# A change to a kernel

A Trainium2 kernel in raw Bass. Each change is traced through the code before it is run; then its result is given, and at the end why.

## The inputs

From the reference program:

~~~python
kernel_name = 'mk_seq_preln_d1_jaxref_r4_4bebd8'
~~~

The reference program's inputs, by name, type and shape:

~~~text
L0_attn_x: float32 [4, 2048, 256]
L0_attn_Wq: float32 [256, 128]
L0_attn_bq: float32 [128]
L0_attn_Wk: float32 [256, 128]
L0_attn_bk: float32 [128]
L0_attn_Wv: float32 [256, 128]
L0_attn_bv: float32 [128]
L0_attn_Wa: float32 [256, 1]
L0_attn_ba: float32 [1]
L0_attn_Wb: float32 [256, 1]
L0_attn_bb: float32 [1]
L0_attn_Wg: float32 [256, 128]
L0_attn_bg: float32 [128]
L0_attn_Wo: float32 [128, 256]
L0_attn_bo: float32 [256]
L0_ffn_gamma_x: float32 [256]
L0_ffn_gamma_slot: float32 [256]
L0_ffn_slot_embeds: float32 [8, 128, 256]
L0_ffn_w1: float32 [256, 1024]
L0_ffn_w2: float32 [1024, 256]
~~~

## The kernel

This version passes the check below. Parts that the changes do not touch are left out, as marked.

~~~python
import math
from contextlib import ExitStack
import concourse.bass as bass
import numpy as np
from concourse import mybir
F32 = mybir.dt.float32
F16 = mybir.dt.float16
ALU = mybir.AluOpType
ACT = mybir.ActivationFunctionType
AX = mybir.AxisListType
P = 128
B = 4
T = 2048
D = 256
C = 128
KD = D // P
# ... lines 17 to 21 left out
E_SLOTS = 1024
HID = 4 * D
NS = E_SLOTS // P
NT = T // P
HS = E_SLOTS // 2
QS = HS // P
NF = HID // P
XW = D + 1
# ... lines 30 to 36 left out
NLV = len(LEVELS)
# ... lines 38 to 44 left out
C_ID, C_BLOCK, C_MASK = 0, P, 2 * P
# ... lines 46 to 55 left out
def attention(nc, block, sem, early, io, x1_dram, X_dram, M_dram, ident_m, ident16, seT, w1s, w2s, XT0, L, cmax, rmax):
    lg_ps, L_ok, cm_ok, rm_ok = early
    with ExitStack() as ctx:
        def sb(name, shape, dt=F32):
            return ctx.enter_context(nc.sbuf_tensor(name, shape, dt))
        def two(name, shape, dt=F32):
            return [sb(f"{name}_{q}_", shape, dt) for q in range(2)]
        taken = [0, 0]
        def room_of_L(z, words):
            flat = L[:, z].rearrange("p t n -> p (t n)")
            at = taken[z]
# ... lines 67 to 70 left out
        ident = const[:, C_ID:C_ID + P]
# ... lines 72 to 137 left out
        slots_g = room_of_L(1, NS * D).rearrange("p (e d) -> p e d", e=NS)
        sp_h, sp_l = [room_of_L(1, NS * D // 2).bitcast(F16).rearrange("p (e d) -> p e d", e=NS) for n in range(2)]
# ... lines 140 to 147 left out
        w1_g = slots_g[:, :, :].rearrange("p e d -> p (e d)").rearrange("p (k n) -> p k n", k=KD)
# ... lines 149 to 151 left out
        def side(ap, l, right):
            return ap.rearrange("p (m two h) -> p m two h", two=2, h=1 << l)[:, :, right, :]
# ... lines 154 to 157 left out
        consts_in, cols_in, pool_consts, dve_consts = (
            sem("consts_in"), sem("cols_in"), sem("pool_consts"), sem("dve_consts"))
        x_in = [sem(f"x_in{q}") for q in range(2)]
        (stats_ok, mv_ok, rstd_a, rstd_ok, shift_ok, xn_ok, xnT_ps, xhT_ok, xlT_ok, kv_ps, kv_ok, kn_ok,
         krn_a, krn_ok, kh_ok, ab_ok, q_ps, q_ok, gate_ps, gate_ok, alpha_ps, db_ok, gam_ok, gbc_ok, kT_ps, kT_ok,
         kk_ps, M_ok, kTg_ok, qTg_ok, khd_ok, moff_ok, xres_ok) = map(sem, (
             "stats_ok mv_ok rstd_a rstd_ok shift_ok xn_ok xnT_ps xhT_ok xlT_ok kv_ps kv_ok kn_ok "
             "krn_a krn_ok kh_ok ab_ok q_ps q_ok gate_ps gate_ok alpha_ps db_ok gam_ok gbc_ok kT_ps kT_ok "
             "kk_ps M_ok kTg_ok qTg_ok khd_ok moff_ok xres_ok").split())
# ... lines 167 to 180 stand in the diff
            for i in range(-4, 0):
                step(i, i % 2)
            with eng.Fori(0, looped) as j:
# ... lines 184 to 191 left out
        def value(eng, v):
            return v if isinstance(v, int) else eng.snap(eng.to_reg(v))
# ... lines 194 to 198 left out
        def _(sp):
# ... lines 200 to 215 left out
            def store_x1(c):
                sp.wait_ge(x1_ok, c + 2)
                sp.dma_start(x1_dram[:, bass.ds(c * P, P), :].rearrange("b p d -> p b d"), x1[:, :, :])\
                    .then_inc(x1_out, 16)
            def store_high(c):
                n = value(sp, c + 1)
                sp.wait_ge(consts_in, N_CONSTS)
                sp.wait_ge(Xh_ok, n)
                sp.dma_start(X_dram[0, :, bass.ds(c * P, P), :].rearrange("b p d -> p b d"), Xh[:, :, :])\
                    .then_inc(X_out, 16)
            def store_low(c):
                n = value(sp, c + 2)
                sp.wait_ge(consts_in, N_CONSTS)
                sp.wait_ge(Xl_ok, n)
                sp.dma_start(X_dram[1, :, bass.ds(c * P, P), :].rearrange("b p d -> p b d"), Xl[:, :, :])\
                    .then_inc(X_out, 16)
            def load_XT0(first, past):
                sp.wait_ge(X_out, 32 * past + 32)
                if first > 0:
                    sp.wait_ge(XT0_in, 32 * XT0_PARTS.index(first) + 32)
                for s in range(2):
                    sp.dma_start_transpose(XT0[:, s * KD:(s + 1) * KD, first * P:past * P],
                                           X_dram[s, 0, first * P:past * P, :]).then_inc(XT0_in, 16)
            load_first(0)
            sp.dma_start(const[:, C_ID:C_ID + P], io["const"][:, C_ID:C_ID + P]).then_inc(ident_in, 16)
# ... lines 241 to 255 left out
                (w1_in, io["L0_ffn_w1"].rearrange("(k p) n -> p k n", p=P)),
                (w2_in, io["L0_ffn_w2"].rearrange("(f p) n -> p f n", p=P)),
            ):
# ... lines 259 to 265 stand in the diff
                if live(i):
                    store_high(i)
                if live(i + 1):
# ... lines 269 to 276 left out
        @block.gpsimd
        def _(pool):
# ... lines 279 to 288 left out
            def norm(c):
# ... lines 290 to 294 left out
                pool.tensor_tensor(shift[:, :], pool_zeros[:, :], mv[:, :, 0], ALU.subtract).then_inc(rstd_a, 1)
# ... lines 296 to 299 left out
            def residual(c, q):
                pool.wait_ge(x_in[q], x_arrived(c, q))
                if isinstance(c, int) and c == 0:
                    pool.wait_ge(consts_in, N_CONSTS)
                if later(c, 2):
                    pool.wait_ge(x1_ok, c)
                pool.tensor_tensor(xres[q][:, :, :], x[q][:, :, :], over_batches(bo[:, :], D), ALU.add)\
                    .then_inc(xres_ok, 1)
# ... lines 308 to 330 left out
            def cut(c, q, n):
                pool.wait_ge(M_ok, c + 1)
                at = C_MASK + n * P
# ... lines 334 to 342 left out
            def output_norm(c):
                n = c + 1
                pool.wait_ge(var2_ok, n)
                pool.tensor_tensor(rvar[:, :], var2[:, :], neg_half[:, :], ALU.pow)
                pool.tensor_tensor(shift2[:, :], pool_zeros[:, :], mv2[:, :, 0], ALU.subtract).then_inc(shift2_a, 1)
                pool.wait_ge(shift2_a, n)
                pool.tensor_tensor(shift2[:, :], shift2[:, :], rvar[:, :], ALU.mult).then_inc(shift2_ok, 1)
# ... lines 350 to 377 left out
        def _(dve):
# ... lines 379 to 445 left out
            def column(c, s):
# ... lines 447 to 453 left out
                dve.tensor_tensor(Zc[:, :, s + 1:], old, tmp[:, :, s + 1:], ALU.subtract).then_inc(col_ok, 1)
            def columns_done(c):
# ... lines 456 to 458 left out
                dve.sem_inc(base_ok, 1)
            def doubling(c, q, n):
                dve.wait_ge(Z_ps, NLV * c + n + 1)
                if n < NCUT:
                    l = CUTS[n]
                    Zr = side(Z[q][:, :, :].rearrange("p b t -> p (b t)"), l, 1)
                    dve.tensor_tensor(Zr, Zr, packed(bank[3][:, 0:B * HP], l), ALU.subtract).then_inc(Z_ok, 1)
                else:
                    Zr = Z[q][0:HP, :, HP:]
                    dve.tensor_tensor(Zr, Zr, bank[3][0:HP, 0:B * HP].rearrange("p (b t) -> p b t", b=B),
                                      ALU.subtract).then_inc(Z_ok, 1)
            def right_side(c, q):
                dve.wait_ge(kr_ps, c + 1)
                dve.tensor_tensor(X0[:, :, :], kvab[q][:, :, C:2 * C], by_batch[0], ALU.subtract).then_inc(X0_ok, 1)
# ... lines 473 to 479 left out
            def weights(c, q):
                dve.wait_ge(sc_ps, c + 1)
                dve.tensor_tensor(PT[:, :, :], by_batch[1], gamb[q][:, :, :], ALU.mult).then_inc(PT_ok, 1)
# ... lines 483 to 485 left out
            def residual(c, q):
                dve.wait_ge(xres_ok, c + 1)
                dve.wait_ge(x1_out, 16 * c + 16)
                if later(c, 1):
                    dve.wait_ge(xf_ok, c)
                for h in range(2):
                    hs = slice(2 * h, 2 * h + 2)
                    dve.wait_ge(y_ps, 2 * c + h + 1)
                    last = dve.tensor_tensor(x1[:, hs, :], xres[q][:, hs, :],
                                             bank[h][:, :].rearrange("p (b d) -> p b d", b=2), ALU.add)
                last.then_inc(x1_ok, 1)
            def statistics(c, h):
# ... lines 498 to 503 left out
                if h == 1:
                    last.then_inc(stats2_ok, 1)
            def moments(c):
                n = value(dve, c + 1)
                dve.wait_ge(dve_consts, 1)
                dve.wait_ge(stats2_ok, n)
                for b in range(B):
                    last = dve.bn_aggr(mv2[:, b, :], stats2[:, b, :])
                last.then_inc(mv2_ok, 1)
                dve.wait_ge(mv2_ok, n)
                dve.scalar_tensor_tensor(guard[:, :], mv2[:, :, 1], RMS_GUARD, rms_eps[:, :], ALU.mult, ALU.add)\
                    .then_inc(guard_ok, 1)
            def variance(c):
                dve.wait_ge(guard_ok, c + 1)
                dve.tensor_tensor(var2[:, :], mv2[:, :, 1], guard[:, :], ALU.max).then_inc(var2_ok, 1)
            def low_part(c):
                dve.wait_ge(Xh_ok, c + 1)
                dve.tensor_tensor(Xl[:, :, :], xf[:, :, :], Xh[:, :, :], ALU.subtract).then_inc(Xl_ok, 1)
            def mixture_weights(step):
                if step == 1:
                    dve.wait_ge(mix_in, N_MIX)
                    dve.scalar_tensor_tensor(gxs[:, :], gx[:, :], math.sqrt(D), gs[:, :], ALU.mult, ALU.mult)\
                        .then_inc(gxs_ok, 1)
# ... lines 527 to 544 stand in the diff
                dve.wait_ge(gxs_ok, 1)
# ... lines 546 to 558 stand in the diff
                dve.tensor_copy(ident16[:, :], ident)
                dve.tensor_copy(Zc[:, :, 0:1], over_batches(const[:, C_EYE:C_EYE + 1], 1))
                dve.tensor_copy(ident_m[:, :], ident).then_inc(dve_consts, 1)
                for w, w2 in ((wkv, wkv2), (wqg, wqg2)):
                    dve.tensor_scalar(w2[0][:, :, :], w[:, :, :], WSCALE, None, ALU.mult).then_inc(dve_consts, 1)
                for n, (w, w2) in enumerate(((wkv, wkv2), (wqg, wqg2))):
                    dve.wait_ge(dve_consts, 3 + n)
                    dve.scalar_tensor_tensor(w2[1][:, :, :], w[:, :, :], WSCALE, w2[0][:, :, :],
                                             ALU.mult, ALU.subtract).then_inc(dve_consts, 1)
            def step(i, q):
                r = 1 - q
                at = i if isinstance(i, int) else None
# ... lines 571 to 652 left out
            def early_maxima(t):
                if t == 0:
                    dve.memset(cmax[:, :], -3.0e38).then_inc(cm_ok, 1)
                dve.wait_ge(L_ok[t % 2], t // 2 + 3)
                dve.wait_ge(cm_ok, t + 1)
                dve.tensor_tensor(cmax[:, 0:HS], cmax[:, 0:HS], L[:, 0, t, :], ALU.max).then_inc(cm_ok, 1)
# ... lines 659 to 663 left out
        def _(act):
# ... lines 665 to 779 left out
            def step(i, q):
                r = 1 - q
                at = i if isinstance(i, int) else None
# ... lines 783 to 839 left out
        def _(pe):
# ... lines 841 to 843 left out
            def turn_x(c, h):
# ... lines 845 to 847 left out
                for k in range(KD):
                    for b in range(2):
                        at = (k * 2 + b) * P
# ... lines 851 to 918 left out
            def doubling(c, q, n):
                done = value(pe, NLV * c + n + 1)
                pe.wait_ge(pool_consts, 1)
                pe.wait_ge(P1T_ok, done)
# ... lines 923 to 972 left out
            def outputs(c, last_one):
# ... lines 974 to 976 left out
                for h in range(2):
                    for b in range(2):
                        last = pe.matmul(bank[h][:, b * D:(b + 1) * D], OT[:, 2 * h + b, :], wo[:, :],
# ... lines 980 to 986 stand in the diff
                        pe.wait_ge(seT_ok, e - 2)
                    half16 = bank[5 + e % 3][:, 0:256].bitcast(F16)
                    for s, part in enumerate((sp_h, sp_l)):
                        for k in range(KD):
                            at = (s * KD + k) * P
                            last = pe.transpose(half16[:, at:at + P], part[:, e, k * P:(k + 1) * P], ident16[:, :])
                    last.then_inc(seT_ps, 1)
            def step(i, q):
                r = 1 - q
                at = i if isinstance(i, int) else None
# ... lines 997 to 1058 left out
            def early_logits(t):
                if t == 0:
                    pe.wait_ge(seT_ok, NS)
                    pe.wait_ge(XT0_in, 32)
                if t in XT0_PARTS:
                    pe.wait_ge(XT0_in, 32 * XT0_PARTS.index(t) + 64)
                pe.wait_ge(L_ok[t % 2], t // 2 + 1)
                c = 0
                for k in range(KD):
                    for sx, ss in PARTS3:
                        last = pe.matmul(bank[4 + t % 4][:, :], XT0[:, sx * KD + k, t * P:(t + 1) * P],
                                         seT[:, ss, k, 0:HS], start=(c == 0), stop=(c == 3 * KD - 1))
                        c += 1
                last.then_inc(lg_ps[t % 2], 1)
            steps(pe, step)
# ... lines 1074 to 1080 stand in the diff
        return v if isinstance(v, int) else eng.snap(eng.to_reg(v))
    with ExitStack() as ctx:
        def sb(name, shape, dt=F32):
            return ctx.enter_context(nc.sbuf_tensor("m_" + name, shape, dt))
        def two(name, shape, dt=F32):
            return [sb(f"{name}{p}", shape, dt) for p in range(2)]
        def sem(name):
            return ctx.enter_context(nc.semaphore("m_" + name))
        def sems(name):
            return [sem(f"{name}{p}") for p in range(2)]
        zero = sb("zero", [P, 1])
        X = sb("X", [P, 2, NT, XS], F16)
        table = sb("table", [P, 2])
        rmin = sb("rmin", [P, NT])
        nrm = sb("nrm", [P, NT])
        mcol = sb("mcol", [P, NS])
        Mb = sb("Mb", [P, E_SLOTS])
# ... lines 1098 to 1105 stand in the diff
        sTl = sb("sTl", [P, KD, HS], F16)
        hf = E
        hh = sb("hh", [P, NF, HS], F16)
# ... lines 1109 to 1122 stand in the diff
        acc = [[wide[2 * v + q // 2][:, 512 * (q % 2):512 * (q % 2) + XW] for q in range(QS)] for v in range(2)]
        sT_bank = wide[0]
        up = [wide[1][:, 512 * p:512 * p + HS] for p in range(2)]
        down = [wide[2][:, 512 * p:512 * p + D] for p in range(2)]
        co = [wide[3][:, 512 * p:512 * p + XW] for p in range(2)]
        pc = sem("pool_consts")
        X_in, XT_in, A_dve, cT_ps, mc_ok, Mb_ps, Mb_ok = map(sem, (
            "X_in XT_in A_dve cT_ps mc_ok Mb_ps Mb_ok").split())
# ... lines 1131 to 1140 stand in the diff
                sp.sem_inc(o_out[p], 16)
            def load_XT(b):
                for s in range(2):
                    sp.dma_start_transpose(XT[:, s * KD:(s + 1) * KD, :],
                                           X_dram[s, bass.ds(b, 1), :, :].rearrange("b t d -> (b t) d"))\
                        .then_inc(XT_in, 16)
            def load_X(b):
                sp.wait_ge(pc, 1)
                with sp.Fori(0, NT) as j:
                    for s in range(2):
# ... lines 1151 to 1167 stand in the diff
                sp.wait_ge(cT_ps, 2 * b + 2)
                load_XT(b + 1)
                done = value(sp, (2 * b + 2) * HB + 2)
                sp.wait_ge(pc, 1)
                sp.wait_ge(B_ps[1], done)
# ... lines 1173 to 1175 left out
            for p in range(2):
                sp.wait_ge(o_out[p], 16 * B * HB + 16)
        @block.gpsimd
        def _(pool):
            pool.wait_ge(X_out, 32 * NCH + 32)
            pool.wait_ge(x1_out, 16 * NCH + 16)
# ... lines 1182 to 1185 left out
            pool.memset(Ph[:, :, D:], WSCALE)
            pool.memset(Pl[:, :, D:], 0.0).then_inc(pc, 1)
        @block.vector
        def _(dve):
            for p in range(2):
# ... lines 1191 to 1197 stand in the diff
            def maxima(b, z, g, t):
                nb, tile, half_at = b + 1, 4 * g + t, slice(z * HS, (z + 1) * HS)
                dve.wait_ge(L_ok[t % 2], (2 * b + z) * HB + 2 * g + t // 2 + 3)
                dve.wait_ge(cm_ok, 2 * NT * b + nb + z * NT + tile)
                dve.tensor_tensor(cmax[:, half_at], cmax[:, half_at], L[:, z, bass.ds(tile, 1), :]
                                  .rearrange("q a n -> q (a n)"), ALU.max).then_inc(cm_ok, 1)
                dve.tensor_reduce(rmax[:, bass.ds(z * NT + tile, 1)], L[:, z, bass.ds(tile, 1), :]
                                  .rearrange("q a n -> q (a n)"), AX.X, ALU.max, negate=True)\
                    .then_inc(rm_ok, 1)
            def first_half(b):
                dve.memset(cmax[:, :], -3.0e38).then_inc(cm_ok, 1)
                with dve.Fori(0, NT // 4) as g:
                    for t in range(4):
                        maxima(b, 0, g, t)
            def batch(b):
# ... lines 1213 to 1217 left out
                def shifted(v, g, t):
                    p, s = t % 2, 2 * b + v
                    dve.wait_ge(E_ok[p], s * HB + 2 * g + t // 2 + 1)
                    dve.tensor_tensor(Dm[p][:, :],
                                      L[:, v, bass.ds(4 * g + t, 1), :]
                                      .rearrange("q a n -> q (a n)"),
                                      Mb[:, v * HS:(v + 1) * HS], ALU.subtract).then_inc(D_ok[p], 1)
                def low(v, g, t):
                    p, s = t % 2, 2 * b + v
                    dve.wait_ge(Eh_ok[p], s * HB + 2 * g + t // 2 + 1)
                    dve.tensor_tensor(El[t % 4][:, :], E[t % 4][:, :], Eh[t % 4][:, :], ALU.subtract)\
                        .then_inc(El_ok[p], 1)
                def slots_out(v, qs):
                    s = 2 * b + v
                    dve.wait_ge(B_ps[1], (s + 1) * HB + 2)
# ... lines 1233 to 1241 left out
                def slots_low(v):
                    dve.wait_ge(sTh_ok, 2 * b + v + 1)
                    dve.tensor_tensor(sTl[:, :, :].rearrange("q k n -> q (k n)"), sT_bank[:, :],
                                      sTh[:, :, :].rearrange("q k n -> q (k n)"), ALU.subtract).then_inc(sTl_ok, 1)
# ... lines 1246 to 1250 left out
                def processed_low(v):
                    for q in range(QS):
                        dve.wait_ge(Ph_ok[q % 2], (2 * b + v) * (QS // 2) + q // 2 + 1)
                        dve.tensor_tensor(Pl[:, v * QS + q, 0:D], down[q % 2], Ph[:, v * QS + q, 0:D],
                                          ALU.subtract).then_inc(Pl_ok[q % 2], 1)
# ... lines 1256 to 1270 left out
                for v in range(2):
# ... lines 1272 to 1285 left out
                    for t in range(4 * loops, NT):
# ... lines 1287 to 1291 left out
                        if v == 0 and t == NT - 2:
                            dve.wait_ge(rm_ok, 2 * NT * nb)
                            dve.tensor_tensor(rmin[:, :], rmax[:, 0:NT], rmax[:, NT:], ALU.min).then_inc(rmin_ok, 1)
                        if v == 0 and t == NT - 1:
                            dve.wait_ge(rmin_ok, nb)
# ... lines 1297 to 1330 stand in the diff
            batch(B - 1)
        @block.scalar
        def _(act):
            act.wait_ge(X_out, 32 * NCH + 32)
            act.wait_ge(x1_out, 16 * NCH + 16)
# ... lines 1336 to 1341 stand in the diff
                act.wait_ge(lg_ps[t % 2], n)
                act.copy(L[:, z, bass.ds(4 * g + t, 1), :].rearrange("q a n -> q (a n)"),
                         lg[t % 4]).then_inc(L_ok[t % 2], 1)
            def first_half(b):
                with act.Fori(0, NT // 4) as g:
                    for t in range(4):
                        logits_out(b, 0, g, t)
            def batch(b):
                nb = value(act, b + 1)
                def maxima_out(z):
                    act.wait_ge(Mb_ps, 2 * b + z + 1)
                    act.copy(Mb[:, z * HS:(z + 1) * HS], Mb_bank[z][:, 0:HS]).then_inc(Mb_ok, 1)
                def exps(v, g, t):
# ... lines 1355 to 1358 left out
                    act.activation(E[t % 4][:, :], Dm[p][:, :], ACT.Exp, bias=eshift[:, 0:1]).then_inc(E_ok[p], 1)
                def high_exps(v, g, t):
# ... lines 1361 to 1364 left out
                    act.copy(Eh[t % 4][:, :], E[t % 4][:, :]).then_inc(Eh_ok[p], 1)
                def slots_high(v):
                    act.wait_ge(sT_ps, 2 * b + v + 1)
                    act.copy(sTh[:, :, :].rearrange("q k n -> q (k n)"), sT_bank[:, :]).then_inc(sTh_ok, 1)
# ... lines 1369 to 1374 left out
                def hidden_high(v):
                    for p in range(2):
                        act.wait_ge(El_ok[p], (2 * b + 2) * HB + 2)
                    hidden(v, 0)
                    for f in range(NF):
                        if f + 1 < NF:
                            hidden(v, f + 1)
                        act.wait_ge(hf_ok[f % 2], (2 * b + v) * (NF // 2) + f // 2 + 1)
                        act.copy(hh[:, f, :], hf[f % 4][:, :]).then_inc(hh_ok[f % 2], 1)
                def processed_high(v):
# ... lines 1385 to 1400 stand in the diff
                maxima_out(0)
                with act.Fori(0, NT // 4 - 2) as g:
                    for t in range(4):
# ... lines 1404 to 1410 left out
                for v in range(2):
# ... lines 1412 to 1421 left out
                    with act.Fori(0, loops) as g:
# ... lines 1423 to 1426 left out
                        if t + 1 < NT:
                            exps(v, 0, t + 1)
                        high_exps(v, 0, t)
# ... lines 1430 to 1448 stand in the diff
            batch(B - 1)
        @block.tensor
        def _(pe):
            pe.wait_ge(pc, 1)
# ... lines 1453 to 1458 stand in the diff
                for k in range(KD):
                    for sx, ss in PARTS3:
                        last = pe.matmul(lg[t % 4], XT[:, sx * KD + k, bass.ds((4 * g + t) * P, P)],
                                         seT[:, ss, k, z * HS:(z + 1) * HS],
# ... lines 1463 to 1465 left out
            def first_half(b):
                pe.wait_ge(XT_in, 32 * b + 32)
                for t in range(4):
                    if t == 2:
                        for p in range(2):
                            pe.wait_ge(o_ok[p], HB * b + 1)
# ... lines 1472 to 1475 left out
            def batch(b):
                nb = value(pe, b + 1)
                def turn_maxima(z):
                    pe.wait_ge(cm_ok, 2 * NT * b + nb + (z + 1) * NT)
                    for e in range(QS):
                        at = z * HS + e * P
# ... lines 1482 to 1489 left out
                for t in range(4):
                    logits(b, 1, 0, t)
                    if t == 1:
                        for p in range(2):
                            pe.wait_ge(Tl_ok[p], HB * b + 1)
# ... lines 1495 to 1499 left out
                def dispatch(v, g, t, first=False):
                    p = t % 2
                    pe.wait_ge(El_ok[p], (2 * b + v) * HB + 2 * g + t // 2 + 3)
# ... lines 1503 to 1519 left out
                def hidden(v):
                    s = 2 * b + v
                    pe.wait_ge(sTl_ok, s + 1)
                    for f in range(NF):
# ... lines 1524 to 1526 left out
                        for k in range(KD):
                            for sw, ss in PARTS3:
                                last = pe.matmul(up[f % 2], w1s[:, sw, k, f * P:(f + 1) * P], sT[ss][:, k, :],
# ... lines 1530 to 1532 left out
                def processed(v):
                    s = 2 * b + v
                    for q in range(QS):
                        pe.wait_ge(Pl_ok[q % 2], s * (QS // 2) + q // 2 + 1)
                        c = 0
                        for f in range(NF):
                            if q == 0:
                                pe.wait_ge(hl_ok[f % 2], s * (NF // 2) + f // 2 + 3)
                            for sh, sw in PARTS3:
                                last = pe.matmul(down[q % 2], hT[sh][:, f, q * P:(q + 1) * P], w2s[:, sw, f, :],
# ... lines 1543 to 1565 stand in the diff
                pe.wait_ge(pc, 1)
                pe.wait_ge(X_in, arrived)
                pe.wait_ge(Mb_ok, 2 * b + 1)
# ... lines 1569 to 1571 left out
                with pe.Fori(0, NT // 4 - 2) as g:
# ... lines 1573 to 1592 left out
                turn(0, 0)
                processed(1)
                turn(0, 1)
                cut_to = value(pe, nb * QS + 1)
# ... lines 1597 to 1608 stand in the diff
            batch(B - 1)
def build(nc, io, out):
    with ExitStack() as ctx:
        x1_dram = nc.dram_tensor("x1_dram", (B, T, D), F32, kind="Internal").ap()
        M_dram = nc.dram_tensor("M_dram", (NBK, BS, B, BS), F32, kind="Internal").ap()
        X_dram = nc.dram_tensor("X_dram", (2, B, T, D), F16, kind="Internal").ap()
        def sb(name, shape, dt=F32):
            return ctx.enter_context(nc.sbuf_tensor(name, shape, dt))
        ident = sb("ident", [P, P])
        ident16 = sb("ident16", [P, P], F16)
        seT = sb("seT", [P, 2, KD, E_SLOTS], F16)
        w1s = sb("w1s", [P, 2, KD, HID], F16)
        w2s = sb("w2s", [P, 2, NF, D], F16)
        XT = sb("XT", [P, 2 * KD, T], F16)
        L = sb("L", [P, 2, NT, HS])
        cmax = sb("cmax", [P, E_SLOTS])
        rmax = sb("rmax", [P, 2 * NT])
        def sem(name):
            return ctx.enter_context(nc.semaphore("a_" + name))
# ... lines 1628 to 1634 stand in the diff
def kernel(**inputs):
    import numpy as _np
    import concourse.bacc as _bacc
# ... lines 1638 to 1649 left out
~~~

## The check

Each version is built for the chip and then run in the instruction-level simulator with its race detector on. The run must end, and the outputs must be finite and agree with the reference within bounds. A version can fail by a data race, a semaphore race, a deadlock, NaN or inf, wrong values, a read of memory that it has not written, or a refusal by the build. The simulator fills memory that was never written with NaN and refuses most reads of bytes that still belong to an earlier tile.

## Change 1, to the kernel above

~~~diff
--- before.py
+++ after.py
@@ -167,14 +167,14 @@
         (M_out, Mrep_in, tmp_ok, col_ok, base_ok, Z0_ok, ZT_ps, ZT_ok, P1T_ps, P1T_ok, Z_ps, Z_ok) = map(sem, (
             "M_out Mrep_in tmp_ok col_ok base_ok Z0_ok ZT_ps ZT_ok P1T_ps P1T_ok Z_ps Z_ok").split())
         (kr_ps, rt_ps, X0_ok, S_ok, U_ps, U_ok, UT_ps, UT_ok, R_ps, R_ok, sc_ps, PT_ok, OT_ps, OT_ok, y_ps, x1_ok,
-         x1_out, stats2_ok, mv2_ok, guard_ok, var2_ok, rvar_ok, shift2_a, shift2_ok, xf_ok, Xh_ok, Xl_ok,
+         x1_out, stats2_ok, mv2_ok, guard_ok, var2_ok, shift2_a, shift2_ok, xf_ok, Xh_ok, Xl_ok,
          X_out) = map(sem, (
              "kr_ps rt_ps X0_ok S_ok U_ps U_ok UT_ps UT_ok R_ps R_ok sc_ps PT_ok OT_ps OT_ok y_ps x1_ok "
-             "x1_out stats2_ok mv2_ok guard_ok var2_ok rvar_ok shift2_a shift2_ok xf_ok Xh_ok Xl_ok X_out").split())
-        (ident_in, XT0_in, mix_in, sq_ok, sn_g, srn_ok, gxs_ok, slg_ok, slh_ok, sll_ok,
-         w1g_ok, w1h_ok, w2h_ok, seT_ps, seT_ok) = map(sem, (
-             "ident_in XT0_in mix_in sq_ok sn_g srn_ok gxs_ok slg_ok slh_ok sll_ok "
-             "w1g_ok w1h_ok w2h_ok seT_ps seT_ok").split())
+             "x1_out stats2_ok mv2_ok guard_ok var2_ok shift2_a shift2_ok xf_ok Xh_ok Xl_ok X_out").split())
+        (ident_in, XT0_in, mix_in, sq_ok, sn_g, srn_ok, gxs_ok, slots_ok,
+         w1_ok, w2h_ok, seT_ps, seT_ok) = map(sem, (
+             "ident_in XT0_in mix_in sq_ok sn_g srn_ok gxs_ok slots_ok "
+             "w1_ok w2h_ok seT_ps seT_ok").split())
         N_CONSTS = 13 * 16
         N_MIX = 6 * 16
         def steps(eng, step, looped=NCH // 2 - 2):
@@ -259,7 +259,7 @@
                 sp.dma_start(dst, src, allow_slow_non_contiguous=True).then_inc(mix_in, 16)
             def step(i, q):
                 if isinstance(i, int) and i == NCH - 2:
-                    sp.wait_ge(sll_ok, 1)
+                    sp.wait_ge(slots_ok, 3)
                     load_XT0(0, XT0_PARTS[0])
                 if isinstance(i, int) and i == NCH - 1:
                     load_XT0(XT0_PARTS[0], XT0_PARTS[1])
@@ -527,18 +527,18 @@
                     for k in range(KD):
                         last = dve.tensor_scalar(w1_g[:, k, :], w1_in[:, k, :], gx_col[:, k:k + 1], WSCALE,
                                                  ALU.mult, ALU.mult)
-                    last.then_inc(w1g_ok, 1)
+                    last.then_inc(w1_ok, 1)
                 elif step == 2:
                     dve.tensor_scalar(w2s[:, 0, :, :], w2_in, WSCALE, None, ALU.mult).then_inc(w2h_ok, 1)
                 elif step == 3:
-                    dve.wait_ge(w1g_ok, 1)
-                    dve.tensor_copy(w1s[:, 0, :, :], w1_g).then_inc(w1h_ok, 1)
+                    dve.wait_ge(w1_ok, 1)
+                    dve.tensor_copy(w1s[:, 0, :, :], w1_g).then_inc(w1_ok, 1)
                 elif step == 4:
                     dve.wait_ge(w2h_ok, 1)
                     dve.scalar_tensor_tensor(w2s[:, 1, :, :], w2_in, WSCALE, w2s[:, 0, :, :],
                                              ALU.mult, ALU.subtract)
                 elif step == 5:
-                    dve.wait_ge(w1h_ok, 1)
+                    dve.wait_ge(w1_ok, 2)
                     dve.tensor_tensor(w1s[:, 1, :, :], w1_g, w1s[:, 0, :, :], ALU.subtract)
             def slots_scaled():
                 dve.wait_ge(srn_ok, 1)
@@ -546,13 +546,13 @@
                 for e in range(NS):
                     last = dve.scalar_tensor_tensor(slots_g[:, e, :], slots_in[:, e, :], srn[:, e:e + 1], gxs[:, :],
                                                     ALU.mult, ALU.mult)
-                last.then_inc(slg_ok, 1)
+                last.then_inc(slots_ok, 1)
             def slots_high():
-                dve.wait_ge(slg_ok, 1)
-                dve.tensor_copy(sp_h[:, :, :], slots_g[:, :, :]).then_inc(slh_ok, 1)
+                dve.wait_ge(slots_ok, 1)
+                dve.tensor_copy(sp_h[:, :, :], slots_g[:, :, :]).then_inc(slots_ok, 1)
             def slots_low():
-                dve.wait_ge(slh_ok, 1)
-                dve.tensor_tensor(sp_l[:, :, :], slots_g[:, :, :], sp_h[:, :, :], ALU.subtract).then_inc(sll_ok, 1)
+                dve.wait_ge(slots_ok, 2)
+                dve.tensor_tensor(sp_l[:, :, :], slots_g[:, :, :], sp_h[:, :, :], ALU.subtract).then_inc(slots_ok, 1)
             def prepare():
                 dve.wait_ge(consts_in, N_CONSTS)
                 dve.wait_ge(ident_in, 16)
@@ -980,7 +980,7 @@
                                          start=True, stop=True)
                     last.then_inc(y_ps, 1)
             def turn_slots(es):
-                pe.wait_ge(sll_ok, 1)
+                pe.wait_ge(slots_ok, 3)
                 pe.wait_ge(dve_consts, 2)
                 for e in es:
                     if e >= 3:
@@ -1074,7 +1074,7 @@
             for t in range(NT):
                 early_logits(t)
         return X_out, x1_out
-def moe(nc, block, early, handed, x1_dram, X_dram, ident, seT, w1s, w2s, XT, L, cmax, rmax, out):
+def moe(nc, block, early, handed, x1_dram, X_dram, ident, ident16, seT, w1s, w2s, XT, L, cmax, rmax, out):
     lg_ps, L_ok, cm_ok, rm_ok = early
     X_out, x1_out = handed
     def value(eng, v):
@@ -1098,8 +1098,10 @@
         eshift = sb("eshift", [P, 1])
         Dm = two("Dm", [P, HS])
         E = [sb(f"E{u}", [P, HS]) for u in range(4)]
-        Eh = [sb(f"Eh{u}", [P, HS], F16) for u in range(4)]
-        El = [sb(f"El{u}", [P, HS], F16) for u in range(4)]
+        Eh_room, El_room = sb("Eh", [P, 4 * HS], F16), sb("El", [P, 4 * HS], F16)
+        Eh = [Eh_room[:, u * HS:(u + 1) * HS] for u in range(4)]
+        El = [El_room[:, u * HS:(u + 1) * HS] for u in range(4)]
+        Wh = [Eh_room[:, 0:E_SLOTS], Eh_room[:, E_SLOTS:], El_room[:, 0:E_SLOTS], El_room[:, E_SLOTS:]]
         rden = sb("rden", [P, QS])
         sl = sb("sl", [P, QS, D])
         sTh = sb("sTh", [P, KD, HS], F16)
@@ -1109,14 +1111,14 @@
         hl = sb("hl", [P, NF, HS], F16)
         Ph = sb("Ph", [P, NS, XS], F16)
         Pl = sb("Pl", [P, NS, XS], F16)
-        Ec = two("Ec", [P, E_SLOTS])
-        Th = two("Th", [P, E_SLOTS], F16)
+        Wl = [sb(f"Wl{u}", [P, E_SLOTS], F16) for u in range(4)]
+        Th = [sb(f"Th{u}", [P, NS, P], F16) for u in range(4)]
         Tl = two("Tl", [P, E_SLOTS], F16)
         cden = two("cden", [P, 1])
         x1t = two("x1t", [P, D])
         o = two("o", [P, D])
         wide = [ctx.enter_context(nc.psum_tensor(f"m_wide{n}", [P, 1024], F32)) for n in range(4)]
-        tp = wide[0:2]
+        tp = [wide[p][:, 0:E_SLOTS // 2].bitcast(F16) for p in range(2)]
         lg = [wide[2 + u // 2][:, 512 * (u % 2):512 * (u % 2) + HS] for u in range(4)]
         cT_bank = wide[0::2]
         Mb_bank = wide[1::2]
@@ -1131,10 +1133,13 @@
         rmin_ok = sem("rmin_ok")
         rd_ok, sl_ok, sT_ps, sTh_ok, sTl_ok = map(sem, "rd_ok sl_ok sT_ps sTh_ok sTl_ok".split())
         (D_ok, E_ok, Eh_ok, El_ok, B_ps, up_ps, hf_ok, hh_ok, hl_ok, dn_ps, Ph_ok, Pl_ok,
-         Ec_ok, tp_ps, Th_ok, Tl_ok, co_ps, cd_ok, o_ok, o_out, x1_in) = [sems(x) for x in (
+         tp_ps, Tl_ok, co_ps, cd_ok, o_ok, o_out, x1_in) = [sems(x) for x in (
              "D_ok E_ok Eh_ok El_ok B_ps up_ps hf_ok hh_ok hl_ok dn_ps Ph_ok Pl_ok "
-             "Ec_ok tp_ps Th_ok Tl_ok co_ps cd_ok o_ok o_out x1_in").split()]
+             "tp_ps Tl_ok co_ps cd_ok o_ok o_out x1_in").split()]
         HB = NT // 2
+        QB = NT // 4
+        Ec_ok, Wh_ok, Wl_ok, turning = map(sem, "Ec_ok Wh_ok Wl_ok turning".split())
+        T_in = [sem(f"T_in{u}") for u in range(4)]
         @block.sync
         def _(sp):
             for p in range(2):
@@ -1151,17 +1156,45 @@
                         sp.dma_start(X[:, s, bass.ds(j, 1), 0:D].rearrange("q a d -> q (a d)"),
                                      X_dram[s, bass.ds(b, 1), bass.ds(j * P, P), :]
                                      .rearrange("b q d -> (b q) d")).then_inc(X_in, 16)
+            def turn(b, k, t):
+                m = value(sp, b * NT + 4 * k + t + 1)
+                n = value(sp, b * HB + 2 * k + t // 2 + 1)
+                sp.wait_ge(pc, 1)
+                sp.wait_ge(co_ps[t % 2], n)
+                sp.sem_inc(turning, 1)
+                sp.wait_ge(Wh_ok, m)
+                sp.sem_inc(turning, 1)
+                sp.dma_start_transpose(Th[t][:, :, :], Wh[t]).then_inc(T_in[t], 16)
+            def residual(b, k, t):
+                p, h = t % 2, 2 * k + t // 2
+                n = value(sp, b * HB + h + 1)
+                at = value(sp, h * 2 * P + p * P)
+                sp.wait_ge(pc, 1)
+                sp.wait_ge(o_ok[p], n)
+                sp.dma_start(x1t[p][:, :], x1_dram[bass.ds(b, 1), bass.ds(at, P), :]
+                             .rearrange("b q d -> (b q) d")).then_inc(x1_in[p], 16)
+            def result(b, k, t):
+                p, h = t % 2, 2 * k + t // 2
+                n = value(sp, b * HB + h + 2)
+                at = value(sp, h * 2 * P + p * P)
+                sp.wait_ge(pc, 1)
+                sp.wait_ge(o_ok[p], n)
+                sp.dma_start(out[bass.ds(b, 1), bass.ds(at, P), :]
+                             .rearrange("b q d -> (b q) d"), o[p][:, :]).then_inc(o_out[p], 16)
             def results(b):
-                with sp.Fori(0, HB) as h:
-                    n = value(sp, b * HB + h + 1)
-                    for p in range(2):
-                        sp.wait_ge(o_ok[p], n)
-                        sp.dma_start(x1t[p][:, :], x1_dram[bass.ds(b, 1), bass.ds(h * 2 * P + p * P, P), :]
-                                     .rearrange("b q d -> (b q) d")).then_inc(x1_in[p], 16)
-                    for p in range(2):
-                        sp.wait_ge(o_ok[p], n + 1)
-                        sp.dma_start(out[bass.ds(b, 1), bass.ds(h * 2 * P + p * P, P), :]
-                                     .rearrange("b q d -> (b q) d"), o[p][:, :]).then_inc(o_out[p], 16)
+                for t in range(4):
+                    turn(b, 0, t)
+                for t in range(2):
+                    residual(b, 0, t)
+                with sp.Fori(0, QB - 1) as k:
+                    for t in range(4):
+                        result(b, k, t)
+                        residual(b, k if t < 2 else k + 1, (t + 2) % 4)
+                        turn(b, k + 1, t)
+                for t in range(4):
+                    result(b, QB - 1, t)
+                    if t < 2:
+                        residual(b, QB - 1, t + 2)
             sp.sem_inc(XT_in, 32)
             load_X(0)
             with sp.Fori(0, B - 1) as b:
@@ -1191,7 +1224,6 @@
                 dve.sem_inc(El_ok[p], 2)
                 dve.sem_inc(hl_ok[p], 2)
                 dve.sem_inc(Pl_ok[p], 1)
-                dve.sem_inc(Tl_ok[p], 1)
                 dve.sem_inc(o_ok[p], 1)
             dve.wait_ge(X_out, 32 * NCH + 32)
             dve.wait_ge(x1_out, 16 * NCH + 16)
@@ -1297,34 +1329,42 @@
                             dve.tensor_scalar(nrm[:, :], rmin[:, :], ESHIFT, None, ALU.add).then_inc(A_dve, 1)
                         if v == 1 and t < 4 * loops + QS:
                             slots_out(0, [t - 4 * loops])
+                def split_weights(k, t):
+                    row = L[:, :, bass.ds(4 * k + t, 1), :].rearrange("q z a n -> q z (a n)")
+                    m, done = b * QB + k + 1, b * NT + 4 * k + t + 1
+                    dve.wait_ge(Ec_ok, done)
+                    dve.wait_ge(T_in[t], 16 * m)
+                    dve.tensor_copy(Wh[t].rearrange("q (z n) -> q z n", z=2), row).then_inc(Wh_ok, 1)
+                    dve.wait_ge(Wh_ok, done)
+                    dve.wait_ge(tp_ps[t % 2], b * HB + 2 * k + t // 2 + 1)
+                    dve.tensor_tensor(Wl[t][:, :].rearrange("q (z n) -> q z n", z=2), row,
+                                      Wh[t].rearrange("q (z n) -> q z n", z=2), ALU.subtract).then_inc(Wl_ok, 1)
                 slots_low(0)
                 slots_out(1, range(QS))
                 hidden_low(0)
                 slots_low(1)
                 processed_low(0)
+                split_weights(0, 0)
                 hidden_low(1)
-                def low_weights(h, p):
-                    n = b * HB + h + 1
-                    dve.wait_ge(Th_ok[p], n)
-                    dve.tensor_tensor(Tl[p][:, :], tp[p][:, :], Th[p][:, :], ALU.subtract).then_inc(Tl_ok[p], 1)
                 def finish(h, p):
                     n = b * HB + h + 1
-                    dve.wait_ge(co_ps[p], n)
+                    dve.wait_ge(co_ps[p], n + 1)
                     dve.reciprocal(cden[p][:, :], co[p][:, D:D + 1]).then_inc(cd_ok[p], 1)
                     dve.wait_ge(cd_ok[p], n)
                     dve.wait_ge(x1_in[p], 16 * n)
                     dve.wait_ge(o_out[p], 16 * n)
                     dve.scalar_tensor_tensor(o[p][:, :], co[p][:, 0:D], cden[p][:, 0:1], x1t[p][:, :],
                                              ALU.mult, ALU.add).then_inc(o_ok[p], 1)
-                low_weights(0, 0)
+                split_weights(0, 1)
                 processed_low(1)
-                low_weights(0, 1)
-                with dve.Fori(0, HB - 1) as h:
-                    for p in range(2):
-                        finish(h, p)
-                        low_weights(h + 1, p)
-                for p in range(2):
-                    finish(HB - 1, p)
+                for t in range(2, 4):
+                    split_weights(0, t)
+                with dve.Fori(0, QB - 1) as k:
+                    for t in range(4):
+                        finish(2 * k + t // 2, t % 2)
+                        split_weights(k + 1, t)
+                for t in range(4):
+                    finish(2 * (QB - 1) + t // 2, t % 2)
             with dve.Fori(0, B - 1) as b:
                 batch(b)
                 first_half(dve.snap(b + 1))
@@ -1336,6 +1376,7 @@
             act.wait_ge(pc, 1)
             for p in range(2):
                 act.sem_inc(E_ok[p], 1)
+                act.sem_inc(Tl_ok[p], 1)
             def logits_out(b, z, g, t):
                 n = value(act, (2 * b + z) * HB + 2 * g + t // 2 + 1)
                 act.wait_ge(pc, 1)
@@ -1385,16 +1426,14 @@
                     for q in range(QS):
                         act.wait_ge(dn_ps[q % 2], (2 * b + v) * (QS // 2) + q // 2 + 1)
                         act.copy(Ph[:, v * QS + q, 0:D], down[q % 2]).then_inc(Ph_ok[q % 2], 1)
-                def weights(h, p):
-                    n = value(act, b * HB + h + 1)
-                    act.wait_ge(pc, 1)
-                    act.wait_ge(tp_ps[p], n)
-                    act.activation(Ec[p][:, :].rearrange("q (z n) -> q z n", z=2), L[:, :, bass.ds(2 * h + p, 1), :].rearrange("q z a n -> q z (a n)"),
-                                   ACT.Exp, bias=nrm[:, bass.ds(2 * h + p, 1)]).then_inc(Ec_ok[p], 1)
-                def high(h, p):
-                    n = b * HB + h + 1
+                def weights(k, t):
+                    row = L[:, :, bass.ds(4 * k + t, 1), :].rearrange("q z a n -> q z (a n)")
+                    act.activation(row, row, ACT.Exp, bias=nrm[:, bass.ds(4 * k + t, 1)]).then_inc(Ec_ok, 1)
+                def low_turned(k, t):
+                    p, n = t % 2, b * HB + 2 * k + t // 2 + 1
                     act.wait_ge(tp_ps[p], n + 1)
-                    act.copy(Th[p][:, :], tp[p][:, :]).then_inc(Th_ok[p], 1)
+                    act.wait_ge(co_ps[p], n)
+                    act.copy(Tl[p][:, :], tp[p]).then_inc(Tl_ok[p], 1)
                 for t in range(4):
                     logits_out(b, 1, 0, t)
                 act.activation(table[:, 0:1], zero[:, :], ACT.Exp)
@@ -1430,19 +1469,23 @@
                 slots_high(0)
                 act.wait_ge(A_dve, nb)
                 weights(0, 0)
+                weights(0, 1)
                 hidden_high(0)
                 slots_high(1)
                 processed_high(0)
                 hidden_high(1)
-                high(0, 0)
+                low_turned(0, 0)
                 act.activation(table[:, 1:2], zero[:, :], ACT.Exp)
-                weights(0, 1)
+                weights(0, 2)
                 processed_high(1)
-                with act.Fori(0, HB - 1) as h:
-                    for p in range(2):
-                        weights(h + 1, p)
-                        high(h + p, 1 - p)
-                high(HB - 1, 1)
+                weights(0, 3)
+                low_turned(0, 1)
+                with act.Fori(0, QB - 1) as k:
+                    for t in range(4):
+                        weights(k + 1, t)
+                        low_turned(k + (t + 2) // 4, (t + 2) % 4)
+                for t in range(2, 4):
+                    low_turned(QB - 1, t)
             with act.Fori(0, B - 1) as b:
                 batch(b)
                 first_half(act.snap(b + 1))
@@ -1453,6 +1496,9 @@
             for p in range(2):
                 pe.sem_inc(B_ps[p], 2)
                 pe.sem_inc(tp_ps[p], 1)
+                pe.sem_inc(co_ps[p], 1)
+            for u in range(4):
+                pe.sem_inc(T_in[u], 16)
             def logits(b, z, g, t):
                 pe.wait_ge(L_ok[t % 2], (2 * b + z) * HB + 2 * g + t // 2 + 1)
                 c = 0
@@ -1543,23 +1589,23 @@
                                                  start=(c == 0), stop=(c == 3 * NF - 1))
                                 c += 1
                         last.then_inc(dn_ps[q % 2], 1)
-                def turn(h, p):
-                    n = b * HB + h + 1
-                    pe.wait_ge(Ec_ok[p], n)
+                def turn(k, t):
+                    p, n = t % 2, b * HB + 2 * k + t // 2 + 1
+                    pe.wait_ge(Wl_ok, b * NT + 4 * k + t + 1)
                     pe.wait_ge(Tl_ok[p], n)
                     for e in range(NS):
-                        last = pe.transpose(tp[p][:, e * P:(e + 1) * P], Ec[p][:, e * P:(e + 1) * P], ident[:, :])
+                        last = pe.transpose(tp[p][:, e * P:(e + 1) * P], Wl[t][:, e * P:(e + 1) * P], ident16[:, :])
                     last.then_inc(tp_ps[p], 1)
-                def combine(h, p):
-                    n = b * HB + h + 1
+                def combine(k, t):
+                    p, n = t % 2, b * HB + 2 * k + t // 2 + 1
                     pe.wait_ge(Tl_ok[p], n + 1)
+                    pe.wait_ge(T_in[t], 16 * (b * QB + k + 2))
                     pe.wait_ge(o_ok[p], n)
                     c = 0
                     for e in range(NS):
                         es = slice(e * P, (e + 1) * P)
-                        for a, pp in ((Th, Ph), (Th, Pl), (Tl, Ph)):
-                            last = pe.matmul(co[p], a[p][:, es], pp[:, e, 0:XW], start=(c == 0),
-                                             stop=(c == 3 * NS - 1))
+                        for a, pp in ((Th[t][:, e, :], Ph), (Th[t][:, e, :], Pl), (Tl[p][:, es], Ph)):
+                            last = pe.matmul(co[p], a, pp[:, e, 0:XW], start=(c == 0), stop=(c == 3 * NS - 1))
                             c += 1
                     last.then_inc(co_ps[p], 1)
                 arrived = value(pe, 32 * NT * nb)
@@ -1597,12 +1643,14 @@
                 pe.wait_ge(pc, 1)
                 for p in range(2):
                     pe.wait_ge(Pl_ok[p], cut_to)
-                with pe.Fori(0, HB - 1) as h:
-                    for p in range(2):
-                        combine(h, p)
-                        turn(h + 1, p)
-                for p in range(2):
-                    combine(HB - 1, p)
+                with pe.Fori(0, QB - 1) as k:
+                    for t in range(4):
+                        combine(k, t)
+                        turn(k + (t + 2) // 4, (t + 2) % 4)
+                for t in range(4):
+                    combine(QB - 1, t)
+                    if t < 2:
+                        turn(QB - 1, t + 2)
             with pe.Fori(0, B - 1) as b:
                 batch(b)
                 first_half(pe.snap(b + 1))
@@ -1628,7 +1676,7 @@
         early = [[sem(f"lg_ps{p}") for p in range(2)], [sem(f"L_ok{p}") for p in range(2)], sem("cm_ok"), sem("rm_ok")]
         block = ctx.enter_context(nc.Block())
         handed = attention(nc, block, sem, early, io, x1_dram, X_dram, M_dram, ident, ident16, seT, w1s, w2s, XT, L, cmax, rmax)
-        moe(nc, block, early, handed, x1_dram, X_dram, ident, seT, w1s, w2s, XT, L, cmax, rmax, out)
+        moe(nc, block, early, handed, x1_dram, X_dram, ident, ident16, seT, w1s, w2s, XT, L, cmax, rmax, out)
 _INS = ["L0_attn_x", "L0_attn_Wq", "L0_attn_bq", "L0_attn_Wk", "L0_attn_bk", "L0_attn_Wv", "L0_attn_bv",
         "L0_attn_Wa", "L0_attn_ba", "L0_attn_Wb", "L0_attn_bb", "L0_attn_Wg", "L0_attn_bg", "L0_attn_Wo",
         "L0_attn_bo", "L0_ffn_gamma_x", "L0_ffn_gamma_slot", "L0_ffn_slot_embeds", "L0_ffn_w1", "L0_ffn_w2"]
~~~

### Trace

1. The hunks, in order.
 - Attention semaphores: `rvar_ok` goes. `slg_ok/slh_ok/sll_ok` become `slots_ok`, and `w1g_ok/w1h_ok` become `w1_ok`. Waits change in SP, DVE and PE.
 - `moe` gains `ident16`. Eh and El become two rooms [P,2048] F16, with `Wh[0..3]` laid over them.
 - `Ec` goes, `Wl` has four buffers, and `Th` has four of [P,8,128]. `tp` becomes a 1024-wide F16 view of one bank in wide[0] and one in wide[1].
 - New semaphores are Ec_ok, Wh_ok, Wl_ok, turning and T_in[4]. The Tl_ok seed moves from DVE to ACT. co_ps gets a seed of 1 and T_in a seed of 16, both by PE.
 - SP gets `turn`, `residual`, `result`. DVE gets `split_weights`. ACT exponentiates L in place and gets `low_turned`. PE transposes `Wl`, and `combine` reads `Th[t]`.

2. Merged attention semaphores. `slots_scaled` raises slots_ok to 1, `slots_high` waits 1 and gives 2, `slots_low` waits 2 and gives 3. SP and PE wait for 3. All increments are DVE's, each behind the previous wait. w1_ok goes 1 at step 1, 2 at step 3, with step 5 waiting 2. `output_norm` as printed uses only var2_ok, shift2_a and shift2_ok. Nothing is lost.

3. Semaphore count. Attention drops 1+3. moe drops 4 (Ec_ok and Th_ok pairs) and adds 8. The net is 0, so the limit is no nearer.

4. SBUF space. Minus 8192 (Ec) and 4096 (Th), plus 8192 (Wl) and 8192 (Th): net +4096. Is there room?
 - Outer: 512+256+8192+8192+8192+16384+65536+4096+128 = 111488.
 - moe with XS=264 (its line is left out): X 16896, small ones about 200, Mb 4096, Dm 4096, E 8192, Eh/El 8192, sl 4096, sTh/sTl 4096, hh/hl 16384, Ph/Pl 8448, Wl 8192, Th 8192, Tl 4096, x1t/o 4096 = 99272.
 - The total is 210760 against about 208 KiB. Slack is about 2 KB. Each further XS element costs 96 bytes, so XS up to about 286 fits. XW is 257, so a modest padding fits.

5. Operand legality. `pe.transpose` has F16 in, F16 PSUM out and `ident16`, the form `turn_slots` already uses. Eight blocks of 128 F16 are 2048 bytes, exactly one bank. ACT reads F16 from PSUM, which the Trainium skill's PSUM page allows. The DMA transpose is 2-byte, issued from SP and writes SBUF. `load_XT` issues from SP too, so one transposing stream exists, as the DMA page requires. Out `[p,e,q]` from in `[q, e*128+p]` matches the XT layout, so `Th[t][:, e, :]` is the stationary block `combine` needs.

6. Wh over Eh/El. `split_weights(0,0)` follows `slots_out(1,...)`, which waits `B_ps[1] >= (s+1)*HB+2`. All dispatch matmuls have then finished, since PE matmuls complete in order. `hf = E` is a different buffer. In the next batch ACT writes Eh only after new logits from PE. PE has waited Wl_ok to the last split and T_in to the last DMA. DVE's El writes follow `finish`, whose co_ps wait follows those T_in waits. Ordered.

7. L in place. Could `weights` overwrite a row still being read? `A_dve` follows the rm_ok waits, and ACT's last v=1 exps consumed the shifted rows DVE read from L. Next batch, ACT rewrites L row 0, while DVE splits are now readers. PE's last turn waits `Wl_ok` b*16+16 before the logits that raise lg_ps. That closes it.

8. Split slots, batch 0. `split(0,0)`: Ec_ok 1, T_in[0] 16 (seed), tp_ps[0] 1 (seed). `split(0,2)`: tp_ps[0] 2, that is turn(0,0). `split(1,0)`: T_in[0] 32, tp_ps[0] 3, that is turn(0,2), later than the needed turn(0,0). The copy to Wh and its read are separated by `Wh_ok >= done`. Can T_in's first wait be met by a DMA? No: that DMA waits for Wh_ok behind it. T_in is 16 at first DMA use, against the DMA page's advice of 0. XT_in and o_out are seeded likewise, and every T_in wait counts the seed, so the arithmetic is consistent.

9. Tl and tp. `low_turned` n: tp_ps n+1 says turn n-1 is done; co_ps n says combine n-2 of that parity, the last Tl[p] reader, is done. Turn waits Tl_ok n, so tp has been drained. Per batch each parity gets 8 increments, so the next batch's `Tl_ok >= HB*b+1` holds exactly.

10. Deadlock in the prologue. SP turn(0,2) needs co_ps[0] 2, so combine(0,0) must run: it needs Tl_ok[0] 2, T_in[0] 32, o_ok[0] 1. None needs x1. SP turn(0,3) needs combine(0,1): PE runs combine(0,0), turn(0,2), combine(0,1). Turn(0,2) needs Wl_ok 3, from a DVE split before any `finish`. Then residual(0,0) and (0,1) are issued and finish(0,0) can run. ACT's low_turned(0,0) needs turn(0,0), which PE issues before processed(1), with split(0,0) ahead of hidden_low(1). No cycle.

11. Middle trip, k.
 - t=0: SP turn(k+1,0) needs combine(k,2): T_in[2] is already issued, o_ok[0] is from finish(2k), and low_turned(k,2) follows weights(k+1,0).
 - t=1: combine(k,3) stands behind turn(k+1,0), which needs split(k+1,0), behind finish(2k,0) and turn(k,2). Available.
 - t=2: needs combine(k+1,0), behind turn(k+1,1). Split(k+1,1) needs turn(k,3), done.
 - t=3: needs combine(k+1,1), behind turn(k+1,2); split(k+1,2) needs turn(k+1,0), done. Its o_ok comes from finish(2k+1,1), fed by residual(k,3) issued at t=1.

12. Last trips (QB=4). The PE loop ends with turn(3,1), then combine(3,0), turn(3,2), combine(3,1), turn(3,3), combine(3,2), combine(3,3). ACT ends with low_turned(3,1), (3,2), (3,3). SP ends with result(3,0), residual(3,2), result(3,1), residual(3,3), then two results. o_out reaches 16*B*HB+16 as waited.

13. Th reuse. turn(k,t) waits co_ps n, covering combine(k-1,t) with one to spare. x1t: residual index h waits o_ok h+1, so finish h-1 is done. PSUM: tp[1] in wide[1] starts after processed(1), and `up` was drained through hl_ok. tp[0] starts after hidden(1), which waited sTl_ok, the last reader of sT_bank.

14. Numbers. Wh is fp16 of the exponential and Wl the remainder; F16 transposes only move them. This is the old Th/Tl split in another order.

15. `turning` is incremented by SP alone and nothing printed waits on it. SP offsets now go through `value` into `bass.ds(at, P)`; whether the builder keeps a bound for that value is not visible.

16. Weighing. No fault follows from the printed lines. The riskiest access is the SBUF-to-SBUF transpose reading `Wh[t]` over Eh/El. It is closed by `dve.wait_ge(T_in[t], 16 * m)` and by PE's T_in waits before the next batch. The remaining risks are the roughly 2 KB of space and the builder's view of the new operands. The forecast is a pass.

Verdict before the run: it passes the check (chance of passing: 77 in 100).

### Result

The version passed the check.

## Why change 1 passed

A near version deadlocked:

~~~text
DeadlockException: Deadlock detected!
simulate(): machine quiescent with 7 timeline(s) still parked — deadlock:
  Core 0: ACT waits for PE, PE waits for ACT.
  The program has branches, so an instruction said to be still to come may never run.
  Core 0: ACT is stuck at I-5839 (TensorCopy, kernel.py:1383): a_lg_ps0 (Sem100) is 9 and must be >= 10. PE I-6954 (Matmult, kernel.py:1506) adds 1 on each pass of its loop, and PE is stuck in that loop at I-6967; 11 more instructions would add to it.
[cut]
~~~

From that version to this one:

~~~diff
--- before.py
+++ after.py
@@ -1377,4 +1377,5 @@
             for p in range(2):
                 act.sem_inc(E_ok[p], 1)
+                act.sem_inc(Tl_ok[p], 1)
             def logits_out(b, z, g, t):
                 n = value(act, (2 * b + z) * HB + 2 * g + t // 2 + 1)
~~~

`Tl_ok` most easily breaks at its seed. Its incrementer moved from DVE's `low_weights` to ACT's `low_turned`, and the initial 1 moved too: DVE's `dve.sem_inc(Tl_ok[p], 1)` is gone, and ACT now has `act.sem_inc(Tl_ok[p], 1)`. In `batch(0)` PE reaches `pe.wait_ge(Tl_ok[p], HB * b + 1)`, a wait for 1, after `logits(b, 1, 0, 1)`. This comes before anything that ACT could turn.

The near version lacks only ACT's line, so `Tl_ok` is 0 there. The early logits give `lg_ps[0]` 8 and second-half tile 0 gives the ninth. Tile 2, which would give the tenth, stands behind PE's wait. ACT's `logits_out` for tile 2 wants (0+1)·8+0+1+1 = 10. This matches "a_lg_ps0 (Sem100) is 9 and must be >= 10", with PE stuck in the same loop. ACT is thus held before its first `low_turned`, the only other increment of `Tl_ok`. The cut message does not name PE's semaphore; `Tl_ok` is the likely one, as the versions differ in nothing else.

The rule comes from the code: a wait for 1 or more ahead of the first real increment must be met by a seed, or left out the first time as `if later(c, 1)` does. With it, each batch adds 8 per parity, so `HB * b + 1` holds in every batch.

The trace in hindsight. Step 9 decided it: eight increments per parity and batch make `Tl_ok >= HB*b+1` hold exactly. That count needs the seed, which step 1 lists, but no step runs batch 0's wait for 1; step 10 gives `combine(0,0)` its `Tl_ok[0]` 2 and leaves out that `turn(0,0)` needs 1. The space sum, 210760 of about 208 KiB, comes out the same but rests on a guessed `XS` of 264. Steps 7 and 13 rest partly on left-out lines (the waits in `exps`, the place of `hidden(1)` in PE's order). The result settles step 15's doubt about SP's computed offsets and that the buffers fit. It does not settle how a chip treats `T_in`, which is 16 at its first DMA: not run.

To carry over. When the engine that increments a semaphore changes, list every wait met before its first real increment in the first batch, and check that some engine still gives the seed those waits count on.
